# A change to a kernel

A Trainium2 kernel in raw Bass. Each change is traced through the code before it is run; then its result is given, and at the end why.

## The inputs

From the reference program:

~~~python
kernel_name = 'mk_adj_ffn_d2_adj_r2_e56d70'
~~~

The reference program's inputs, by name, type and shape:

~~~text
x: float32 [32, 256, 128]
adj: float32 [32, 256, 256]
L0_gnn_W1: float32 [5, 128, 256]
L0_gnn_b1: float32 [5, 256]
L0_gnn_W2: float32 [5, 256, 128]
L0_gnn_b2: float32 [5, 128]
L0_gnn_fusion_w: float32 [5]
L0_ffn_U_i: float32 [128, 128]
L0_ffn_V_i: float32 [128, 128]
L0_ffn_b_i: float32 [128]
L0_ffn_U_f: float32 [128, 128]
L0_ffn_V_f: float32 [128, 128]
L0_ffn_b_f: float32 [128]
L0_ffn_U_c: float32 [128, 128]
L0_ffn_V_c: float32 [128, 128]
L0_ffn_b_c: float32 [128]
L0_ffn_U_o: float32 [128, 128]
L0_ffn_V_o: float32 [128, 128]
L0_ffn_b_o: float32 [128]
L1_gnn_W: float32 [128, 128]
L1_gnn_b: float32 [128]
L1_gnn_alpha: float32 [1]
L1_ffn_gamma: float32 [128]
L1_ffn_beta: float32 [128]
L1_ffn_Wr: float32 [128, 8]
L1_ffn_br: float32 [8]
L1_ffn_W1: float32 [8, 128, 256]
L1_ffn_b1: float32 [8, 256]
L1_ffn_W2: float32 [8, 256, 128]
L1_ffn_b2: float32 [8, 128]
~~~

## The kernel

This version passes the check below. Parts that the changes do not touch are left out, as marked.

~~~python
from contextlib import ExitStack
import concourse.bass as bass
from concourse import mybir
F32 = mybir.dt.float32
F32R = mybir.dt.float32r
BF16 = mybir.dt.bfloat16
F16 = mybir.dt.float16
U32 = mybir.dt.uint32
ALU = mybir.AluOpType
ACT = mybir.ActivationFunctionType
AXX = mybir.AxisListType.X
P = 128
B, T, D = 32, 256, 128
HID = 256
E = 8
GROUPS = [list(range(25)), [0, 1, 2, 3, 4, 5, 6, 7, 8], [0, 9, 10, 11, 12, 13, 14],
          [6, 7, 8, 12, 13, 14], [3, 4, 5, 9, 10, 11]]
NG = len(GROUPS)
NN = 25
OFF = [sum(len(g) for g in GROUPS[:i]) for i in range(NG + 1)]
NP = OFF[-1]
NTILE = -(-NN * B // P)
TT = P // B
STEPS = 8
NGRP = T // STEPS
XPAD = 2
NX = XPAD + T // TT + 4
LN_EPS = 1e-5
SC = 1024.0
LAG = 3
NB2 = B // 2
C_ID = 0
C_SEL = C_ID + P
C_M5 = C_SEL + NP
C_MASK = C_M5 + NG
C_IOTA = C_MASK + 2 * NP
C_ONES = C_IOTA + E
C_SELE = C_ONES + P
C_N = C_SELE + E * P
def runs(nodes):
    out = []
    for j, n in enumerate(nodes):
        if out and out[-1][1] + out[-1][2] == n:
            out[-1][2] += 1
        else:
            out.append([j, n, 1])
    return [tuple(r) for r in out]
RUNS = [(g, j, n, k) for g in range(NG) for j, n, k in runs(GROUPS[g])]
HCHUNKS = [(0, 0, 16), (0, 16, 32)] + [(g, 0, 32) for g in range(1, NG)]
def build(nc, io):
    x_in, adj_in, out = io["x"], io["adj"], io["out"]
    with ExitStack() as ctx:
        def sb(name, shape, dt=F32, where=None):
            return (where or ctx).enter_context(nc.sbuf_tensor(name, shape, dt))
        def psum(name, shape, dt=F32, where=None):
            return (where or ctx).enter_context(nc.psum_tensor(name, shape, dt))
        def sem(name):
            return ctx.enter_context(nc.semaphore(name))
        ln_nodes_d = nc.dram_tensor("ln_nodes_d", (NTILE * P, D), F32, kind="Internal").ap()
        x2_d = nc.dram_tensor("x2_d", ((NGRP + 1) * STEPS * B, D), F32, kind="Internal").ap()
        y_d = nc.dram_tensor("y_d", ((NGRP + 1) * STEPS * B, D), F32, kind="Internal").ap()
        const = sb("const", [P, C_N])
        ident = const[:, C_ID:C_ID + P]
        ones = const[:, C_ONES:C_ONES + P]
        iota8 = const[:, C_IOTA:C_IOTA + E]
        adjT = sb("adjT", [P, B, 2, T])
# ... lines 67 to 71 left out
        NV = 2 * NG + NG + 2 + 2 * E
# ... lines 73 to 78 left out
        brow = sb("brow", [3, 4, P], BF16)
        ones3 = sb("ones3", [3, 2 * P], BF16)
        sel_e = sb("sel_e", [3 * E, E, P], BF16)
        identb = sb("identb", [P, P], BF16)
        alpha = sb("alpha", [P, 1])
# ... lines 84 to 87 left out
        with ExitStack() as rec:
            X = sb("X", [P, NX, D], where=rec)
            us = sb("us", [P, 3, P], where=rec)
            vp = [sb(f"vp{i}", [P, 3, P], BF16, where=rec) for i in range(3)]
            adjn = [sb(f"adjn{i}", [P, 2, T], where=rec) for i in range(2)]
            adjs = sb("adjs", [P, 2, T], where=rec)
            junk = sb("junk", [P, T], where=rec)
            S = sb("S", [P, 2, B, 2], where=rec)
            GC = sb("GC", [P, B, 2], where=rec)
            tanh_c = sb("tanh_c", [P, B], where=rec)
# ... lines 98 to 100 left out
            xbuf = sb("xbuf", [P, STEPS * B], where=rec)
            x2s, ys = sb("x2s", [P, 2, D], where=rec), sb("ys", [P, 2, D], where=rec)
            st_x, mv_x, rs_x = sb("st_x", [P, 2, 6], where=rec), sb("mv_x", [P, 2, 2], where=rec), sb("rs_x", [P, 2], where=rec)
# ... lines 104 to 109 left out
            V = sb("V", [P, 3, P], where=pre)
            U = sb("U", [P, 3, P], where=pre)
# ... lines 112 to 126 left out
            def carve(parts, *shape):
                n = 1
                for k in shape:
                    n *= k
                a = arena[0:parts, used[0]:used[0] + n]
                used[0] += n
                names = "abc"[:len(shape)]
                return a.rearrange(f"p ({' '.join(names)}) -> p {' '.join(names)}", **dict(zip(names[1:], shape[1:])))
            XA = carve(NN, B, D)
# ... lines 136 to 138 left out
            Z = carve(P, B, NP)
# ... lines 140 to 145 left out
            R = St[0:NN]
            O = Z
# ... lines 148 to 153 left out
        def pair(name, shape, dt=F32):
            return [sb(f"{name}{i}", shape, dt) for i in range(2)]
# ... lines 156 to 177 left out
        PB = [psum(f"pb{i}", [P, 512]) for i in range(8)]
# ... lines 179 to 187 left out
        (io_ps, g_ps, gates_ready, cell_ready, tanh_ready, h1_ready, h32_ready, h2_ready, hc_ready,
         xn_ready, xT_ps, xbuf_ready, hT_ps, x2_ready, x2_stored, y_stats, y_aggr, y_rstd, y_ready, y_stored,
         deg_ready, degs_ready, dinv_ready, diag_ready, a_scaled, aT_ps, adjT_ready, x_stats, x_aggr, x_rstd, y_vareps, x_vareps) = (
            sem(n) for n in (
            "io_ps", "g_ps", "gates_ready", "cell_ready", "tanh_ready", "h1_ready", "h32_ready", "h2_ready", "hc_ready",
            "xn_ready", "xT_ps", "xbuf_ready", "hT_ps", "x2_ready", "x2_stored", "y_stats", "y_aggr", "y_rstd",
            "y_ready", "y_stored", "deg_ready", "degs_ready", "dinv_ready", "diag_ready", "a_scaled", "aT_ps",
            "adjT_ready", "x_stats", "x_aggr", "x_rstd", "y_vareps", "x_vareps"))
        adj_loaded = [sem(f"adj_loaded{i}") for i in range(2)]
        (ht_ps, hts_ready, c_ps, x3_ready, m_stats, m_aggr, m_vareps, m_rstd, xh_ready, xhT_ps, xnT_ready, xhi_ready,
# ... lines 198 to 209 left out
        adj_v = adj_in.rearrange("b (c n) m -> n b c m", c=2)
        g_bank, io_bank = [PB[0], PB[1]], [PB[2], PB[3]]
        io_v = [p[:].rearrange("p (q n) -> p q n", q=2) for p in io_bank]
        def bc(ap, shape):
            return ap.to_broadcast(shape)
        def scan_flat(t):
            return t.rearrange("p b k -> p (b k)")
        nodes = lambda a: a[STEPS * B:, :].rearrange("(c m b) d -> m c (b d)", c=2, b=B)
        y_nodes, x2_nodes = nodes(y_d), nodes(x2_d)
        out_v = out.rearrange("b (c n) d -> n b c d", c=2)
        def iterations(eng, body):
            body(0, 0, 0)
            with eng.Fori(0, NB2 // 2 - 1) as it:
                body(it * 2 + 1, 1, it)
                body(it * 2 + 2, 0, it + 1)
            body(NB2 - 1, 1, NB2 // 2 - 1)
        CC = PB[7][:, 0:2 * B].rearrange("p (b k) -> p b k", k=2)
        block = ctx.enter_context(nc.Block())
        @block.sync
        def _(sp):
            for s in range(TT):
                sp.dma_start(X[s * B:(s + 1) * B, XPAD:XPAD + NTILE, :], x_tok[s, :, 0:NTILE, :]).then_inc(ld_x, 16)
            sp.dma_start(adj25[:], adj_in[:, 0:NN, 0:NN].rearrange("b n m -> n b m")).then_inc(ld_adj25, 16)
            sp.dma_start(const[:], io["consts"]).then_inc(ld_const, 16)
            sp.wait_ge(ln_nodes_ready, 1)
            sp.dma_start(ln_nodes_d.rearrange("(n p) d -> p n d", p=P), lnx[:]).then_inc(ln_nodes_stored, 16)
            sp.wait_ge(ln_nodes_stored, 16)
            sp.dma_start(XA, ln_nodes_d[0:NN * B, :].rearrange("(t b) d -> t b d", b=B)).then_inc(XA_loaded, 16)
            sp.dma_start(aW1[:], io["L0_gnn_W1"].rearrange("g d h -> d g h")).then_inc(ld_wa, 16)
            sp.dma_start(aW2[:], io["L0_gnn_W2"].rearrange("g (c h) d -> h g c d", c=2)).then_inc(ld_wa, 16)
            for s in range(TT):
                sp.dma_start(X[s * B:(s + 1) * B, XPAD + NTILE:XPAD + T // TT, :], x_tok[s, :, NTILE:, :]).then_inc(ld_x, 16)
            for i in range(2):
                sp.dma_start(adjn[i][:], adj_v[:, i]).then_inc(adj_loaded[i], 16)
            def group(G, k, more):
                sp.wait_ge(x2_ready, G + 1)
                sp.dma_start(x2_v[:, bass.ds(G * 2, 2), :], x2s[:]).then_inc(x2_stored, 16)
                sp.wait_ge(y_ready, G + 1)
                sp.dma_start(y_v[:, bass.ds(G * 2, 2), :], ys[:]).then_inc(y_stored, 16)
                if more:
                    sp.wait_ge(a_scaled, G + 1)
                    sp.dma_start(adjn[k][:], adj_v[:, bass.ds(G + 2, 1)].rearrange("n o c m -> n (o c) m")).then_inc(adj_loaded[k], 16)
            with sp.Fori(0, NGRP // 2 - 1) as it:
                for k in range(2):
                    group(it * 2 + k, k, True)
            for k in range(2):
                group(NGRP - 2 + k, k, False)
            group(NGRP, 0, False)
            sp.wait_ge(x2_stored, 16 * (NGRP + 1) + 1)
            sp.wait_ge(y_stored, 16 * (NGRP + 1) + 1)
            def load(f, par):
                sp.dma_start(yr[par][:], y_nodes[:, :, bass.ds(f * (2 * D), 2 * D)]).then_inc(cd_loaded[par], 16)
                sp.dma_start(x2r[par][:], x2_nodes[:, :, bass.ds(f * (2 * D), 2 * D)]).then_inc(cd_loaded[par], 16)
            def store(o, par):
                sp.wait_ge(out_ready, o + 1)
                sp.dma_start(out_v[:, bass.ds(o * 2, 2)], outb[par][:]).then_inc(out_stored[par], 16)
            def iteration(j, par, h):
                if not (isinstance(j, int) and j == NB2 - 1):
                    if not isinstance(j, int) or j + 2 < NB2:
                        sp.wait_ge(ht_ps, j + 1)
                        sp.wait_ge(x3_ready, j + 1)
                        load(j + 2, par)
                if not isinstance(j, int) or j > 0:
                    store(j - 1, 1 - par)
            sp.wait_ge(adjT_ready, 2 * NGRP)
            for f in range(2):
                load(f, f)
            iteration(0, 0, 0)
            with sp.Fori(0, NB2 // 2 - 2) as it:
                iteration(it * 2 + 1, 1, it)
                iteration(it * 2 + 2, 0, it + 1)
# ... lines 281 to 284 left out
            for par in range(2):
                sp.wait_ge(out_stored[par], 16 * NB2 // 2 + 1)
        @block.gpsimd
        def _(pool):
            count = [0]
            def link(ins):
                count[0] += 1
                ins.then_inc(pool_chain, 1)
                pool.wait_ge(pool_chain, count[0])
# ... lines 294 to 310 left out
            tp.memset(h2[:], 0.0).then_inc(h2_ready, 1)
            tp.memset(x2s[:, 0, 0:1], 0.0).then_inc(x2_stored, 1)
            tp.memset(ys[:, 0, 0:1], 0.0).then_inc(y_stored, 1)
            tp.memset(X[:, 0:XPAD, :], 0.0).then_inc(state_ready, 1)
            tp.memset(X[:, XPAD + T // TT:, :], 0.0).then_inc(state_ready, 1)
# ... lines 316 to 338 left out
            link(tp.tensor_copy(ones3[:, P:2 * P], ones[0:3, :]))
            tp.tensor_copy(identb[:], ident).then_inc(setup_ready, 1)
            pool.wait_ge(ld_wb, 16 * len(experts))
            link(tp.tensor_copy(b2p[:, 0, :], b2st[:]))
# ... lines 343 to 352 left out
            def y_power(G):
                pool.wait_ge(y_aggr, G + 1)
                pw(ve_y[:], mv_y[:, :, 1], eps2[:], ALU.add).then_inc(y_vareps, 1)
                pool.wait_ge(y_vareps, G + 1)
                pw(rs_y[:], ve_y[:], mhalf[:], ALU.pow).then_inc(y_rstd, 1)
            with pool.Fori(0, NGRP // 2) as it:
                for k in range(2):
                    G = it * 2 + k
                    pool.wait_ge(degs_ready, G + 1)
                    pw(dinv[:], degs[:], mhalf[:], ALU.pow)
                    pw(sdiag[:], degs[:], bc(alpha[:, 0:1], [P, 2]), ALU.mult).then_inc(dinv_ready, 1)
                    y_power(G)
                    pool.wait_ge(x_aggr, G + 1)
# ... lines 366 to 375 left out
            def m_power(f):
                pool.wait_ge(m_aggr, f + 1)
                pw(ve_m[:], mv_m[:, :, 1], eps4[:], ALU.add).then_inc(m_vareps, 1)
                pool.wait_ge(m_vareps, f + 1)
                pw(rs_m[:], ve_m[:], half4[:], ALU.pow).then_inc(m_rstd, 1)
            def keep_x3(f, par, fh):
                pool.wait_ge(out_stored[par], fh * 16 + 1)
                pw(outb[par][:], x3[par][:], bc(ones[:, 0:1].unsqueeze(2).unsqueeze(3), [P, 2, 2, D]), ALU.mult).then_inc(x3_copied, 1)
# ... lines 384 to 391 left out
        def _(pe):
# ... lines 393 to 396 left out
            for c in range(2):
                for b in range(16):
                    m = tr(PB[c][0:NN, b * NN:(b + 1) * NN], A1[:, c * 16 + b, :], ident[0:NN, 0:NN])
                m.then_inc(adjT25_ps, 1)
            pe.wait_ge(Dg_ready, 1)
            for c in range(4):
                mm(PB[2 + c][:, 0:8 * NP], ones[0:NN, :], scan_flat(Dg[:, 8 * c:8 * c + 8, :]), start=True, stop=True).then_inc(dbc_ps, 1)
            pe.wait_ge(ld_small, 16 * 10)
            tr(PB[6][:, 0:P], gw[:], ident)
            tr(PB[6][:, P:P + NV], vrows[:], ident[0:NV, 0:NV]).then_inc(gwT_ps, 1)
            pe.wait_ge(Apk_ready, len(RUNS))
            for c in range(2):
                if c == 1:
                    pe.wait_ge(gwT_sb, 1)
                for i in range(8):
                    q = 8 * c + i
                    m = mm(PB[7 - c][0:2 * NP, i * NP:(i + 1) * NP], scan_flat(Apk[:, 2 * q:2 * q + 2, :]), const[0:NN, C_SEL:C_SEL + NP], start=(i == 0), stop=True, skip_group_check=True)
                m.then_inc(bp_ps, 1)
            pe.wait_ge(XA_loaded, 16)
            for c in range(4):
# ... lines 417 to 419 left out
                for i in range(8):
                    b = 8 * c + i
                    m = mm(PB[c][:, i * NP:(i + 1) * NP], XA[:, b, :], R[:, b, :], start=(i == 0), stop=True, skip_group_check=True)
                m.then_inc(z_ps, 1)
            pe.wait_ge(ld_wa, 32)
# ... lines 425 to 427 left out
            for i in range(2 * len(HCHUNKS)):
# ... lines 429 to 431 left out
                n = len(GROUPS[g])
                mm(hb[i % 4][:, 0:(b1 - b0) * n], aW1[:, g, (i % 2) * P:(i % 2 + 1) * P], Z[:, b0:b1, OFF[g]:OFF[g + 1]], start=True, stop=True).then_inc(h_ps, 1)
            for i, (g, b0, b1) in enumerate(HCHUNKS):
                pe.wait_ge(h_act, i + 1)
# ... lines 436 to 439 left out
                for c in range(2):
                    m = mm(PB[2 + i % 2][:, 0:(b1 - b0) * n], aW2[:, g, c, :], Hh[:, c, b0:b1, OFF[g]:OFF[g + 1]], start=(c == 0), stop=(c == 1))
                m.then_inc(s_ps, 1)
            pe.wait_ge(s_ready, len(HCHUNKS))
            for c in range(4):
                for i in range(4):
                    q = 4 * c + i
                    m = tr(hb[c][0:2 * NP, i * P:(i + 1) * P], scan_flat(St[:, 2 * q:2 * q + 2, :]), ident)
                m.then_inc(sp_ps, 1)
            pe.wait_ge(bd_ready, 2)
            for c in range(4):
                pe.wait_ge(sp_ready, c + 1)
                bank = (PB[2], PB[3], PB[6], PB[7])[c]
                for i in range(4):
                    q = 4 * c + i
                    m = mm(bank[:, i * 2 * NP:(i + 1) * 2 * NP], Sp[:, q, :], scan_flat(Bd[:, q, :, :]), start=(i == 0), stop=True, skip_group_check=True)
                m.then_inc(z2_ps, 1)
            pe.wait_ge(fused_ready, 1)
            for i in range(NTILE):
                m = tr(PB[4 + i // 4][:, (i % 4) * P:(i % 4 + 1) * P], fused[:, i * TT:(i + 1) * TT, :].rearrange("p t b -> p (t b)"), ident)
                if i in (3, NTILE - 1):
                    m.then_inc(f_ps, 1)
            def x_transpose():
                for i in range(2):
                    m = tr(PB[4][:, i * P:(i + 1) * P], xn[:, i, :], ident)
                m.then_inc(xT_ps, 1)
            def x_gate(k, q):
                o = g_bank[k][:, 0:STEPS * B] if q == 2 else io_v[k][:, q, :]
                mm(o, us[:, q, :], xbuf[:], start=(q != 1), stop=False, skip_group_check=True)
            def biases(k):
                for q in range(3):
                    o = g_bank[k][:, 0:STEPS * B] if q == 2 else io_v[k][:, q, :]
                    mm(o, brow[:, q, :], ones3[:], start=False, stop=False, skip_group_check=True)
            pe.wait_ge(x1_ready, 2)
            pe.wait_ge(xn_ready, 1)
            x_transpose()
            pe.wait_ge(setup_ready, 1)
            pe.wait_ge(xbuf_ready, 1)
            for q in (0, 1, 2):
                x_gate(0, q)
            biases(0)
            pe.wait_ge(state_ready, 3)
            with pe.Fori(0, NGRP // 4) as it:
                for q4 in range(4):
                    G, k = it * 4 + q4, q4 % 2
                    for s in range(STEPS):
                        t = it * (4 * STEPS) + (q4 * STEPS + s)
                        cols = slice(s * B, (s + 1) * B)
                        def gate(q, p, h):
                            o = g_bank[k][:, cols] if q == 2 else io_v[k][:, q, cols]
                            return mm(o, vp[p][:, q, :], h[:], start=False, stop=True, skip_group_check=True)
                        pe.wait_ge(h1_ready, t + 1)
                        for q in (0, 1, 2):
                            for p in range(3):
                                gate(q, p, h1)
                        pe.wait_ge(h2_ready, t + 1)
                        for q in (0, 1):
                            for p in range(2):
                                m = gate(q, p, h2)
                        m.then_inc(io_ps, 1)
                        for p in range(2):
                            m = gate(2, p, h2)
                        m.then_inc(g_ps, 1)
                        if s == 0:
                            for i in range(2):
                                m = tr(PB[5][:, i * P:(i + 1) * P], hs[1 - k][:, i * P:(i + 1) * P], ident)
                            m.then_inc(hT_ps, 1)
                        if s == 1:
                            pe.wait_ge(xn_ready, G + 2)
                            x_transpose()
                        if s in (3, 4, 5):
                            if s == 3:
                                pe.wait_ge(xbuf_ready, G + 2)
                            x_gate(1 - k, s - 3)
                        if s == 7:
                            biases(1 - k)
                        if s == 6:
                            pe.wait_ge(a_scaled, G + 1)
                            for c in range(2):
                                for n in range(2):
                                    m = tr(PB[6][:, c * T + n * P:c * T + (n + 1) * P], adjs[:, n, c * P:(c + 1) * P], ident)
                            m.then_inc(aT_ps, 1)
            pe.wait_ge(h2_ready, T + 1)
            for i in range(2):
                m = tr(PB[5][:, i * P:(i + 1) * P], hs[1][:, i * P:(i + 1) * P], ident)
            m.then_inc(hT_ps, 1)
            H = [[PB[0], PB[1]], [PB[2], PB[3]]]
            yT_b, wbc_b, fa, fb = PB[4], PB[5], PB[6], PB[7]
            def aggregate(f, par, fh):
                pe.wait_ge(cd_loaded[par], fh * 32 + 32)
                for bb in range(2):
                    for c in range(2):
                        m = mm(fa[:, bb * T:(bb + 1) * T], yr[par][:, c, bb * D:(bb + 1) * D],
                               adjT[:, bass.ds(f * 2 + bb, 1), c, :].rearrange("p o n -> p (o n)"),
                               start=(bb == 0 and c == 0), stop=(c == 1), skip_group_check=True)
                m.then_inc(ht_ps, 1)
            def project(f):
                for i in range(4):
                    mm(fb[:, i * P:(i + 1) * P], ones3[:, 0:P], brow[:, 3, :], start=(i == 0), stop=False, skip_group_check=True)
                pe.wait_ge(hts_ready, f + 1)
                for i in range(4):
                    m = mm(fb[:, i * P:(i + 1) * P], hts[:, i * P:(i + 1) * P], gnn_wT[:], start=False, stop=True, skip_group_check=True)
                m.then_inc(c_ps, 1)
            def normed_transpose(f):
                pe.wait_ge(xh_ready, f + 1)
                for i in range(4):
                    m = tr(fa[:, i * P:(i + 1) * P], xh[:, i, :], ident)
                m.then_inc(xhT_ps, 1)
            def logits(f):
                pe.wait_ge(xnT_ready, f + 1)
                for i in range(4):
                    m = mm(fb[:, i * E:(i + 1) * E], xnT[:, i * P:(i + 1) * P], wr[:], start=(i == 0), stop=True, skip_group_check=True)
                m.then_inc(logits_ps, 1)
            def weights_transpose(f):
                pe.wait_ge(wp_ready, f + 1)
                for i in range(4):
                    m = mm(fb[0:3 * E, i * P:(i + 1) * P], wp[:, i, :, :].rearrange("p k e -> p (k e)"), identb[:], start=(i == 0), stop=True, skip_group_check=True)
                m.then_inc(wT_ps, 1)
            def layer1(n, e, par):
                if n is not None:
                    pe.wait_ge(gelu_ready, n)
                for c in range(2):
                    for k, (w, x) in enumerate(((w1hi, xhi), (w1lo, xhi), (w1hi, xlo))):
                        m = mm(H[e % 2][c][:], w[:, e, c * P:(c + 1) * P], x[par][:], start=(k == 0), stop=(k == 2))
                m.then_inc(l1_ps, 1)
            def weight_rows(n, e, par):
                if n is not None:
                    pe.wait_ge(gw_ready, n)
                mm(wbc_b[:], sel_e[:, e, :], wT[par][:], start=True, stop=True).then_inc(wbc_ps, 1)
            def layer2(n, e, par):
                if e == 0:
                    for i in range(3):
                        mm(yT_b[:], b2p[:, i, :], wT[par][:], start=(i == 0), stop=False, skip_group_check=True)
                pe.wait_ge(glo_ready, n + 1)
                k = 0
                for c in range(2):
                    for w, g in ((w2hi, ghi), (w2lo, ghi), (w2hi, glo)):
                        k += 1
                        m = mm(yT_b[:], w[:, e, c, :], g[e % 4][:, c, :], start=False, stop=(e == E - 1 and k == 6), skip_group_check=True)
                m.then_inc(l2_ps, 1)
            def out_transpose(o):
                pe.wait_ge(yT_ready, o + 1)
                for i in range(4):
                    m = tr(fb[:, i * P:(i + 1) * P], yTs[:, i * P:(i + 1) * P], ident)
                m.then_inc(yo_ps, 1)
            pe.wait_ge(adjT_ready, 2 * NGRP)
            pe.wait_ge(x2_ready, NGRP + 1)
            aggregate(0, 0, 0)
# ... lines 588 to 630 left out
        def _(act):
            av = nc.scalar.activation
            bsrc = ("L0_ffn_b_i", "L0_ffn_b_o", "L0_ffn_b_c", "L1_gnn_b")
            small = [(V[:, q, :], io[n]) for q, n in enumerate(("L0_ffn_V_i", "L0_ffn_V_o", "L0_ffn_V_c"))]
# ... lines 635 to 638 left out
            more = [(fw[:], io["L0_gnn_fusion_w"].partition_broadcast(P)),
# ... lines 640 to 644 left out
                    (gw[:], io["L1_gnn_W"]),
                    (alpha[:], io["L1_gnn_alpha"].partition_broadcast(P)),
                    (wr[:], io["L1_ffn_Wr"]),
                    (br[:], io["L1_ffn_br"].partition_broadcast(P))]
            for dst, src in more:
                act.dma_start(dst, src).then_inc(ld_small, 16)
            act.wait_ge(dgs_ready, 1)
            av(dgr[:], dgs[:], ACT.Sqrt).then_inc(dgr_ready, 1)
            act.wait_ge(exp_in, 1)
            av(fe[:], fw[:], ACT.Exp, bias=fmax[:, 0:1], accum_out=fs[:]).then_inc(exp_out, 1)
            for c in range(4):
                act.wait_ge(dbc_ps, c + 1)
                av(scan_flat(Dbc[:, 8 * c:8 * c + 8, :]), PB[2 + c][:, 0:8 * NP], ACT.Copy).then_inc(dbc_sb, 1)
            act.wait_ge(gwT_ps, 1)
            av(gnn_wT[:], PB[6][:, 0:P], ACT.Copy)
            av(vcols[:], PB[6][:, P:P + NV], ACT.Copy).then_inc(gwT_sb, 1)
            act.wait_ge(gwT_sb, 1)
            act.wait_ge(ld_wb, 16 * 6)
            av(w1hi[:], wst[:].rearrange("p (e h) -> p e h", e=E), ACT.Copy).then_inc(whi_ready, 1)
            av(w2hi[:], w2st[:], ACT.Copy).then_inc(whi_ready, 1)
            hb = [PB[4], PB[5], PB[0], PB[1]]
            for i in range(0, 2 * len(HCHUNKS), 2):
                g, b0, b1 = HCHUNKS[i // 2]
                n = len(GROUPS[g])
                act.wait_ge(h_ps, i + 1)
                av(Hh[:, 0, b0:b1, OFF[g]:OFF[g + 1]], hb[i % 4][:, 0:(b1 - b0) * n].rearrange("p (b n) -> p b n", n=n),
                   ACT.Relu, bias=ab1[:, g, 0:1]).then_inc(h_act, 1)
            for c in range(4):
                act.wait_ge(sp_ps, c + 1)
                av(Sp[:, 4 * c:4 * c + 4, :].rearrange("p q d -> p (q d)"), hb[c][0:2 * NP, :], ACT.Copy).then_inc(sp_ready, 1)
            act.wait_ge(z2_ready, 4)
            act.wait_ge(gate_ready, 1)
            for g in range(NG):
                n = len(GROUPS[g])
                dst = fused[:, 0:NN, :].rearrange("p t b -> p b t") if g == 0 else O[:, :, OFF[g]:OFF[g + 1]]
                av(dst, Z2[:, :, OFF[g]:OFF[g + 1]], ACT.Relu, scale=gwt[:, g:g + 1], bias=gb2[:, g:g + 1]).then_inc(relu_ready, 1)
            def x_evacuate():
                return av(xbuf[:], PB[4][:, 0:STEPS * B], ACT.Copy)
            act.wait_ge(xT_ps, 1)
            x_evacuate().then_inc(xbuf_ready, 1)
            act.wait_ge(state_ready, 3)
            act.wait_ge(split_ready, 1)
            with act.Fori(0, NGRP // 4) as it:
                for q4 in range(4):
                    G, k = it * 4 + q4, q4 % 2
                    for s in range(STEPS):
                        t = it * (4 * STEPS) + (q4 * STEPS + s)
                        cols = slice(s * B, (s + 1) * B)
                        act.wait_ge(io_ps, t + 1)
                        av(S[:, :, :, 1], io_v[k][:, :, cols], ACT.Sigmoid, scale=1 / SC)
                        act.wait_ge(g_ps, t + 1)
                        av(GC[:, :, 0], g_bank[k][:, cols], ACT.Tanh, scale=1 / SC).then_inc(gates_ready, 1)
                        act.wait_ge(cell_ready, t + 1)
                        av(tanh_c[:], CC[:, :, 1], ACT.Tanh).then_inc(tanh_ready, 1)
                        if s == 0:
                            act.wait_ge(adj_loaded[k], it * 32 + (q4 // 2 * 16 + 16))
                            av(junk[:], adjn[k][:, 0, :], ACT.Copy, accum_out=deg[:, 0:1])
                        if s == 2:
                            act.wait_ge(xT_ps, G + 2)
                            x_evacuate().then_inc(xbuf_ready, 1)
                        if s == 1:
                            av(junk[:], adjn[k][:, 1, :], ACT.Copy, accum_out=deg[:, 1:2]).then_inc(deg_ready, 1)
                        if s in (6, 7):
                            c = s - 6
                            act.wait_ge(aT_ps, G + 1)
                            av(junk[:, 0:1], ident[:, 0:1], ACT.Copy)
                            av(adjT[:, bass.ds(G, 1), c, :].rearrange("p o n -> p (o n)"), PB[6][:, c * T:(c + 1) * T], ACT.Copy,
                               scale=dinv[:, c:c + 1]).then_inc(adjT_ready, 1)
            def aggregate_evacuate(f):
                act.wait_ge(ht_ps, f + 1)
                av(hts[:], PB[6][:], ACT.Copy).then_inc(hts_ready, 1)
            def scaled_evacuate(f, par):
                act.wait_ge(xhT_ps, f + 1)
                av(xnT[:], PB[6][:], ACT.Identity, scale=gamma, bias=beta).then_inc(xnT_ready, 1)
                av(xhi[par][:], PB[6][:], ACT.Identity, scale=gamma, bias=beta).then_inc(xhi_ready, 1)
            def router_tanh(f):
                act.wait_ge(dif_ready, f + 1)
                av(th[:], dif[:], ACT.Tanh, scale=0.5).then_inc(th_ready, 1)
            def weights_evacuate(f, par):
                act.wait_ge(wT_ps, f + 1)
                av(wT[par][:], PB[7][0:3 * E, :], ACT.Copy).then_inc(wT_ready, 1)
            def upper_half(n, e, ring=True):
                if ring:
                    act.wait_ge(l2_ps, n - 3)
                act.wait_ge(gw_ready, n + 1)
                av(ghi[e % 4][:], Gw[e % 2][:], ACT.Copy).then_inc(ghi_ready, 1)
            def y_evacuate(o):
                act.wait_ge(l2_ps, o * E + E)
                av(yTs[:], PB[4][:], ACT.Copy).then_inc(yT_ready, 1)
            aggregate_evacuate(0)
            scaled_evacuate(0, 0)
            router_tanh(0)
            weights_evacuate(0, 0)
            def iteration(j, par, h):
                first, last = (isinstance(j, int) and j == q for q in (0, NB2 - 1))
                f, fpar = j + 1, 1 - par
                for e in range(E):
# ... lines 742 to 745 left out
                    for c in range(2):
                        a = av(Gl[e % 2][:, c, :], PB[2 * (e % 2) + c][:], ACT.Gelu, bias=eb1[:, e, c:c + 1])
                    a.then_inc(gelu_ready, 1)
                    if not (first and e < 1):
# ... lines 750 to 763 left out
        def _(dve):
            v = nc.vector
            count = [0]
            def link(ins):
                count[0] += 1
                ins.then_inc(chain, 1)
                dve.wait_ge(chain, count[0])
            dve.wait_ge(ld_x, 16 * TT)
            for i in range(NTILE):
                ins = v.bn_stats(st_a[:, i, :], X[:, XPAD + i, :])
            link(ins)
            for i in range(NTILE):
# ... lines 776 to 778 left out
            for i in range(NTILE):
                ins = v.tensor_scalar(lnx[:, i, :], X[:, XPAD + i, :], mv_a[:, i, 0:1], rs_a[:, i:i + 1], ALU.subtract, ALU.mult)
            ins.then_inc(ln_nodes_ready, 1)
            dve.wait_ge(ld_adj25, 16)
# ... lines 783 to 811 left out
            link(v.tensor_reduce(fmax[:], fw[:], AXX, ALU.max))
            v.tensor_scalar(fmax[:], fmax[:], -1.0, None, ALU.mult).then_inc(exp_in, 1)
            for c in range(2):
                dve.wait_ge(bp_ps, c + 1)
# ... lines 816 to 824 left out
            dve.wait_ge(whi_ready, 1)
            v.tensor_tensor(w1lo[:], wst[:].rearrange("p (e h) -> p e h", e=E), w1hi[:].bitcast(F32), ALU.subtract)
            dve.wait_ge(gwT_sb, 1)
            hb = [PB[4], PB[5], PB[0], PB[1]]
# ... lines 829 to 839 left out
            dve.wait_ge(whi_ready, 2)
            v.tensor_tensor(w2lo[:], w2st[:], w2hi[:].bitcast(F32), ALU.subtract)
            dve.wait_ge(exp_out, 1)
            link(v.reciprocal(fr[:], fs[:]))
            link(v.tensor_scalar(gwt[:], fe[:], fr[:, 0:1], None, ALU.mult))
            v.tensor_tensor(gb2[:], gwt[:], ab2, ALU.mult).then_inc(gate_ready, 1)
            v.tensor_scalar(alpha[:], alpha[:], 1e-10, None, ALU.max)
            for c in range(4):
                dve.wait_ge(z2_ps, c + 1)
# ... lines 849 to 861 left out
            for G in range(2):
                dve.wait_ge(x1_ready, 1)
                for i in range(2):
                    ins = v.bn_stats(st_x[:, i, :], X[:, XPAD + 2 * G + i, :])
                link(ins)
                for i in range(2):
                    ins = v.bn_aggr(mv_x[:, i, :], st_x[:, i, :])
                ins.then_inc(var_first, 1)
                dve.wait_ge((rstd_first, x_rstd)[G], 1)
                if G == 0:
                    for i in range(2):
                        ins = v.tensor_scalar(xn[:, i, :], X[:, XPAD + i, :], mv_x[:, i, 0:1], rs_x[:, i:i + 1], ALU.subtract, ALU.mult)
                    ins.then_inc(xn_ready, 1)
                    dve.wait_ge(xn_ready, 1)
            dve.wait_ge(x1_ready, 2)
            dve.wait_ge(ld_x, 32 * TT)
            dve.wait_ge(state_ready, 3)
            dve.wait_ge(tiny_ready, 3)
            dve.wait_ge(xT_ps, 1)
            def y_norm(G):
                for i in range(2):
                    ins = v.tensor_scalar(ys[:, i, :], x2s[:, i, :], mv_y[:, i, 0:1], rs_y[:, i:i + 1], ALU.subtract, ALU.mult)
                ins.then_inc(y_ready, 1)
            def h_scaled_add(G, i):
                return v.scalar_tensor_tensor(out=x2s[:, i, :], in0=PB[5][:, i * P:(i + 1) * P], scalar=1 / SC,
                                              in1=X[:, bass.ds(G * 2 + i, 1), :].rearrange("p o d -> p (o d)"), op0=ALU.mult, op1=ALU.add)
            def fill(G, k, s, it):
                def x_tile(i):
                    return X[:, bass.ds(G * 2 + (4 + i), 1), :].rearrange("p o d -> p (o d)")
                if s == 0:
                    dve.wait_ge(x_rstd, G + 1)
                    for i in range(2):
                        ins = v.tensor_scalar(xn[:, i, :], x_tile(i), mv_x[:, i, 0:1], rs_x[:, i:i + 1], ALU.subtract, ALU.mult)
                    ins.then_inc(xn_ready, 1)
                if s == 1:
                    dve.wait_ge(hT_ps, G + 1)
                    dve.wait_ge(x2_stored, G * 16 + 1)
                    h_scaled_add(G, 0)
                    h_scaled_add(G, 1).then_inc(x2_ready, 1)
                if s == 2:
                    dve.wait_ge(deg_ready, G + 1)
                    v.scalar_tensor_tensor(out=degs[:], in0=deg[:], scalar=0.0, in1=deg[:], op0=ALU.is_equal, op1=ALU.add).then_inc(degs_ready, 1)
                    dve.wait_ge(x2_ready, G + 1)
                    for i in range(2):
                        ins = v.bn_stats(st_y[:, i, :], x2s[:, i, :])
                    ins.then_inc(y_stats, 1)
                if s in (3, 4):
                    c = s - 3
                    if s == 3:
                        dve.wait_ge(y_stats, G + 1)
                        dve.wait_ge(dinv_ready, G + 1)
                    a = adjn[k][:, c, c * P:(c + 1) * P]
                    ins = v.scalar_tensor_tensor(out=a, in0=ident, scalar=sdiag[:, c:c + 1], in1=a, op0=ALU.mult, op1=ALU.add)
                    if s == 4:
                        ins.then_inc(diag_ready, 1)
                if s == 3:
                    for i in range(2):
                        ins = v.bn_aggr(mv_y[:, i, :], st_y[:, i, :])
                    ins.then_inc(y_aggr, 1)
                if s == 4:
                    dve.wait_ge(y_stored, G * 16 + 1)
                    dve.wait_ge(y_rstd, G + 1)
                    y_norm(G)
                if s == 5:
                    dve.wait_ge(diag_ready, G + 1)
                    for c in range(2):
                        ins = v.tensor_scalar(adjs[:, c, :], adjn[k][:, c, :], dinv[:, c:c + 1], None, ALU.mult)
                    ins.then_inc(a_scaled, 1)
                if s == 6:
                    for i in range(2):
                        ins = v.bn_stats(st_x[:, i, :], x_tile(i + 2))
                    ins.then_inc(x_stats, 1)
                if s == 7:
                    dve.wait_ge(x_stats, G + 1)
                    v.memset(tick[:, 0:1], 0.0)
                    for i in range(2):
                        ins = v.bn_aggr(mv_x[:, i, :], st_x[:, i, :])
                    ins.then_inc(x_aggr, 1)
            with dve.Fori(0, NGRP // 4) as it:
                for q4 in range(4):
                    G, k = it * 4 + q4, q4 % 2
                    for s in range(STEPS):
                        t = it * (4 * STEPS) + (q4 * STEPS + s)
                        cols = slice(s * B, (s + 1) * B)
                        dve.wait_ge(hc_ready, t + 1)
                        dve.wait_ge(gates_ready, t + 2)
                        v.tensor_tensor_scan(scan_flat(CC), scan_flat(S[:, 0]), scan_flat(GC[:]), 0.0, ALU.mult, ALU.add).then_inc(cell_ready, 1)
                        dve.wait_ge(tanh_ready, t + 1)
                        v.scalar_tensor_tensor(out=h1[:], in0=S[:, 1, :, 1], scalar=SC, in1=tanh_c[:], op0=ALU.mult, op1=ALU.mult).then_inc(h1_ready, 1)
                        v.scalar_tensor_tensor(out=hs[k][:, cols], in0=S[:, 1, :, 1], scalar=SC, in1=tanh_c[:], op0=ALU.mult, op1=ALU.mult).then_inc(h32_ready, 1)
                        dve.wait_ge(h32_ready, t + 1)
                        v.tensor_tensor(h2[:], hs[k][:, cols], h1[:], ALU.subtract).then_inc(h2_ready, 1)
                        v.scalar_tensor_tensor(out=GC[:, :, 1], in0=hs[k][:, cols], scalar=1 / SC, in1=CC[:, :, 1], op0=ALU.mult, op1=ALU.mult).then_inc(hc_ready, 1)
                        fill(G, k, s, it)
# ... lines 956 to 960 left out
            for i in range(2):
                ins = v.bn_stats(st_y[:, i, :], x2s[:, i, :])
            link(ins)
            for i in range(2):
                ins = v.bn_aggr(mv_y[:, i, :], st_y[:, i, :])
            ins.then_inc(y_aggr, 1)
            dve.wait_ge(y_rstd, NGRP + 1)
            dve.wait_ge(y_stored, NGRP * 16 + 1)
            y_norm(NGRP)
            ROUTER_LINKS = 11
            def residual(f, par, fh):
                dve.wait_ge(cd_loaded[par], fh * 32 + 32)
                if not isinstance(f, int) or f >= 2:
                    dve.wait_ge(x3_copied, f - 1)
                dve.wait_ge(c_ps, f + 1)
                v.tensor_tensor(x3[par][:], PB[7][:].rearrange("p (b c d) -> p b c d", b=2, c=2),
                                x2r[par][:].rearrange("p c (b d) -> p b c d", b=2), ALU.add).then_inc(x3_ready, 1)
            def statistics(f, par):
                dve.wait_ge(x3_ready, f + 1)
                v.memset(tick_m[:], 0.0)
                for i in range(4):
                    ins = v.bn_stats(st_m[:, i, :], x3[par][:, i // 2, i % 2, :])
                ins.then_inc(m_stats, 1)
                dve.wait_ge(m_stats, f + 1)
                v.memset(tick_m[:], 0.0)
                for i in range(4):
                    ins = v.bn_aggr(mv_m[:, i, :], st_m[:, i, :])
                ins.then_inc(m_aggr, 1)
            def normalise(f, par):
                dve.wait_ge(m_rstd, f + 1)
                for i in range(4):
                    ins = v.tensor_scalar(xh[:, i, :], x3[par][:, i // 2, i % 2, :], mv_m[:, i, 0:1], rs_m[:, i:i + 1], ALU.subtract, ALU.mult)
                ins.then_inc(xh_ready, 1)
            def halves(f, par):
                dve.wait_ge(xhi_ready, f + 1)
                v.tensor_tensor(xlo[par][:], xnT[:], xhi[par][:].bitcast(F32), ALU.subtract).then_inc(xlo_ready, 1)
            def route(f, part):
                done = [0 if part == 0 else 4]
                def rlink(ins):
                    done[0] += 1
                    ins.then_inc(router_chain, 1)
                    dve.wait_ge(router_chain, f * ROUTER_LINKS + done[0])
                if part == 0:
# ... lines 1004 to 1008 left out
                    rlink(ins)
                    v.tensor_tensor(dif[:], top[:, :, 0], top[:, :, 1], ALU.subtract).then_inc(dif_ready, 1)
                    for i in range(4):
                        ins = v.max_index(top_i[:, i, :], top[:, i, :], lg[:, i, :])
# ... lines 1013 to 1027 left out
            def weighted(n, e, ring):
                if ring:
                    dve.wait_ge(glo_ready, n - 1)
                dve.wait_ge(wbc_ps, n + 1)
                dve.wait_ge(gelu_ready, n + 1)
                v.tensor_tensor(Gw[e % 2][:], Gl[e % 2][:], bc(PB[5][:].unsqueeze(1), [P, 2, 4 * P]), ALU.mult).then_inc(gw_ready, 1)
            def lower_half(n, e):
                dve.wait_ge(ghi_ready, n + 1)
                v.tensor_tensor(glo[e % 4][:], Gw[e % 2][:], ghi[e % 4][:].bitcast(F32), ALU.subtract).then_inc(glo_ready, 1)
            def out_add(o, par, oh):
                dve.wait_ge(x3_copied, o + 1)
                dve.wait_ge(yo_ps, o + 1)
                v.tensor_tensor(outb[par][:], PB[7][:].rearrange("p (b c d) -> p b c d", b=2, c=2), outb[par][:], ALU.add).then_inc(out_ready, 1)
# ... lines 1041 to 1088 left out
_INS = ["x", "adj", "L0_gnn_W1", "L0_gnn_b1", "L0_gnn_W2", "L0_gnn_b2", "L0_gnn_fusion_w",
# ... lines 1090 to 1092 left out
def kernel(**inputs):
    import numpy as np
    import concourse.bacc as bacc
    from concourse.bass_utils import run_bass_kernel_spmd
    nc = bacc.Bacc("TRN2", target_bir_lowering=False, num_devices=1)
    arrays = {f"in_{n}": np.ascontiguousarray(inputs[n]) for n in _INS}
    arrays["in_consts"] = constants()
    io = {n[3:]: nc.dram_tensor(n, a.shape, F32, kind="ExternalInput").ap() for n, a in arrays.items()}
    io["out"] = nc.dram_tensor("out", (B, T, D), F32, kind="ExternalOutput").ap()
    build(nc, io)
    return run_bass_kernel_spmd(nc, [arrays], core_ids=[0]).results[0]["out"]
~~~

## The check

Each version is built for the chip and then run in the instruction-level simulator with its race detector on. The run must end, and the outputs must be finite and agree with the reference within bounds. A version can fail by a data race, a semaphore race, a deadlock, NaN or inf, wrong values, a read of memory that it has not written, or a refusal by the build. The simulator fills memory that was never written with NaN and refuses most reads of bytes that still belong to an earlier tile.

## Change 1, to the kernel above

~~~diff
--- before.py
+++ after.py
@@ -247,7 +247,7 @@
                 sp.wait_ge(y_ready, G + 1)
                 sp.dma_start(y_v[:, bass.ds(G * 2, 2), :], ys[:]).then_inc(y_stored, 16)
                 if more:
-                    sp.wait_ge(a_scaled, G + 1)
+                    sp.wait_ge(a_scaled, G * 2 + 2)
                     sp.dma_start(adjn[k][:], adj_v[:, bass.ds(G + 2, 1)].rearrange("n o c m -> n (o c) m")).then_inc(adj_loaded[k], 16)
             with sp.Fori(0, NGRP // 2 - 1) as it:
                 for k in range(2):
@@ -463,21 +463,21 @@
                 for i in range(2):
                     m = tr(PB[4][:, i * P:(i + 1) * P], xn[:, i, :], ident)
                 m.then_inc(xT_ps, 1)
-            def x_gate(k, q):
-                o = g_bank[k][:, 0:STEPS * B] if q == 2 else io_v[k][:, q, :]
-                mm(o, us[:, q, :], xbuf[:], start=(q != 1), stop=False, skip_group_check=True)
             def biases(k):
                 for q in range(3):
                     o = g_bank[k][:, 0:STEPS * B] if q == 2 else io_v[k][:, q, :]
-                    mm(o, brow[:, q, :], ones3[:], start=False, stop=False, skip_group_check=True)
+                    mm(o, brow[:, q, :], ones3[:], start=(q != 1), stop=False, skip_group_check=True)
+            def x_gate(k, q):
+                o = g_bank[k][:, 0:STEPS * B] if q == 2 else io_v[k][:, q, :]
+                mm(o, us[:, q, :], xbuf[:], start=False, stop=False, skip_group_check=True)
             pe.wait_ge(x1_ready, 2)
             pe.wait_ge(xn_ready, 1)
             x_transpose()
             pe.wait_ge(setup_ready, 1)
             pe.wait_ge(xbuf_ready, 1)
+            biases(0)
             for q in (0, 1, 2):
                 x_gate(0, q)
-            biases(0)
             pe.wait_ge(state_ready, 3)
             with pe.Fori(0, NGRP // 4) as it:
                 for q4 in range(4):
@@ -511,13 +511,13 @@
                             if s == 3:
                                 pe.wait_ge(xbuf_ready, G + 2)
                             x_gate(1 - k, s - 3)
-                        if s == 7:
+                        if s == 2:
                             biases(1 - k)
-                        if s == 6:
-                            pe.wait_ge(a_scaled, G + 1)
+                        if s in (6, 7):
+                            n = s - 6
+                            pe.wait_ge(a_scaled, G * 2 + (n + 1))
                             for c in range(2):
-                                for n in range(2):
-                                    m = tr(PB[6][:, c * T + n * P:c * T + (n + 1) * P], adjs[:, n, c * P:(c + 1) * P], ident)
+                                m = tr(PB[6][:, c * T + n * P:c * T + (n + 1) * P], adjs[:, n, c * P:(c + 1) * P], ident)
                             m.then_inc(aT_ps, 1)
             pe.wait_ge(h2_ready, T + 1)
             for i in range(2):
@@ -684,6 +684,7 @@
             x_evacuate().then_inc(xbuf_ready, 1)
             act.wait_ge(state_ready, 3)
             act.wait_ge(split_ready, 1)
+            av(tanh_c[:], alpha[:, 0:1].to_broadcast([P, B]), ACT.Sigmoid)
             with act.Fori(0, NGRP // 4) as it:
                 for q4 in range(4):
                     G, k = it * 4 + q4, q4 % 2
@@ -705,11 +706,13 @@
                         if s == 1:
                             av(junk[:], adjn[k][:, 1, :], ACT.Copy, accum_out=deg[:, 1:2]).then_inc(deg_ready, 1)
                         if s in (6, 7):
-                            c = s - 6
-                            act.wait_ge(aT_ps, G + 1)
+                            n = s - 6
+                            act.wait_ge(aT_ps, G * 2 + (n + 1))
                             av(junk[:, 0:1], ident[:, 0:1], ACT.Copy)
-                            av(adjT[:, bass.ds(G, 1), c, :].rearrange("p o n -> p (o n)"), PB[6][:, c * T:(c + 1) * T], ACT.Copy,
-                               scale=dinv[:, c:c + 1]).then_inc(adjT_ready, 1)
+                            for c in range(2):
+                                a = av(adjT[:, bass.ds(G, 1), c, n * P:(n + 1) * P].rearrange("p o n -> p (o n)"), PB[6][:, c * T + n * P:c * T + (n + 1) * P], ACT.Copy,
+                                       scale=dinv[:, c:c + 1])
+                            a.then_inc(adjT_ready, 1)
             def aggregate_evacuate(f):
                 act.wait_ge(ht_ps, f + 1)
                 av(hts[:], PB[6][:], ACT.Copy).then_inc(hts_ready, 1)
@@ -878,10 +881,11 @@
             dve.wait_ge(state_ready, 3)
             dve.wait_ge(tiny_ready, 3)
             dve.wait_ge(xT_ps, 1)
+            def y_norm_tile(i):
+                return v.tensor_scalar(ys[:, i, :], x2s[:, i, :], mv_y[:, i, 0:1], rs_y[:, i:i + 1], ALU.subtract, ALU.mult)
             def y_norm(G):
-                for i in range(2):
-                    ins = v.tensor_scalar(ys[:, i, :], x2s[:, i, :], mv_y[:, i, 0:1], rs_y[:, i:i + 1], ALU.subtract, ALU.mult)
-                ins.then_inc(y_ready, 1)
+                y_norm_tile(0)
+                y_norm_tile(1).then_inc(y_ready, 1)
             def h_scaled_add(G, i):
                 return v.scalar_tensor_tensor(out=x2s[:, i, :], in0=PB[5][:, i * P:(i + 1) * P], scalar=1 / SC,
                                               in1=X[:, bass.ds(G * 2 + i, 1), :].rearrange("p o d -> p (o d)"), op0=ALU.mult, op1=ALU.add)
@@ -898,6 +902,7 @@
                     dve.wait_ge(x2_stored, G * 16 + 1)
                     h_scaled_add(G, 0)
                     h_scaled_add(G, 1).then_inc(x2_ready, 1)
+                    v.bn_stats(st_x[:, 0, :], x_tile(2))
                 if s == 2:
                     dve.wait_ge(deg_ready, G + 1)
                     v.scalar_tensor_tensor(out=degs[:], in0=deg[:], scalar=0.0, in1=deg[:], op0=ALU.is_equal, op1=ALU.add).then_inc(degs_ready, 1)
@@ -921,16 +926,15 @@
                 if s == 4:
                     dve.wait_ge(y_stored, G * 16 + 1)
                     dve.wait_ge(y_rstd, G + 1)
-                    y_norm(G)
+                    y_norm_tile(0)
                 if s == 5:
+                    y_norm_tile(1).then_inc(y_ready, 1)
                     dve.wait_ge(diag_ready, G + 1)
-                    for c in range(2):
-                        ins = v.tensor_scalar(adjs[:, c, :], adjn[k][:, c, :], dinv[:, c:c + 1], None, ALU.mult)
-                    ins.then_inc(a_scaled, 1)
+                if s in (5, 6):
+                    c = s - 5
+                    v.tensor_scalar(adjs[:, c, :], adjn[k][:, c, :], dinv[:, c:c + 1], None, ALU.mult).then_inc(a_scaled, 1)
                 if s == 6:
-                    for i in range(2):
-                        ins = v.bn_stats(st_x[:, i, :], x_tile(i + 2))
-                    ins.then_inc(x_stats, 1)
+                    v.bn_stats(st_x[:, 1, :], x_tile(3)).then_inc(x_stats, 1)
                 if s == 7:
                     dve.wait_ge(x_stats, G + 1)
                     v.memset(tick[:, 0:1], 0.0)
~~~

### Trace

1. Hunks.
- SP `group`: the wait becomes `a_scaled >= G*2+2` before reloading `adjn[k]`.
- PE prologue: `biases` takes `start=(q != 1)` and runs first; `x_gate` gets `start=False`. Banks PB[0..3].
- PE loop: `biases(1-k)` moves from s=7 to s=2; the PB[6] transposes split over s=6,7 by `n`; `a_scaled`, `aT_ps` count twice per group.
- ACT prologue: new Sigmoid reading `alpha`, writing `tanh_c`.
- ACT loop: PB[6] evacuation split by `n`, four copies per group into `adjT`, wait `aT_ps >= G*2+n+1`.
- DVE: `y_norm` split into `y_norm_tile`; `bn_stats` into `st_x[:,0]` moves to s=1; `y_norm_tile(1)` to s=5; `adjs` scaling split over s=5,6; `st_x[:,1]` stays at s=6.

2. Counts. `a_scaled` gains 1 at s=5 and 1 at s=6: after G=0 it is 2, after G=31 it is 64. PE waits 1,2 (G=0), 33,34 (G=16), 63,64 (G=31); SP waits 2 for G=0, 60 for G=29. `aT_ps` gains one per s in (6,7), and ACT waits the same numbers. `adjT_ready` still gains 2 per group, 64 = `2 * NGRP`. All thresholds are reachable exactly.

3. Cycles? PE after gate t=8G+7 waits for `a_scaled >= 2G+2`, given in DVE fill s=6, which comes before `h1_ready` of s=7. ACT at s=7 waits for `aT_ps`, issued by PE right after gate s=7. DVE s=5 raises `y_ready` without a wait on SP. No cycle forms.

4. Accumulation flags. `biases(k)`: q=0 starts `io_bank[k]`, clearing the bank's bits; q=1 has `start=False` and overwrites columns 256..511 where bits are clear; q=2 starts `g_bank[k]`. `x_gate` at s=3,4,5 adds, then the gates of the next group add. `ones3[:]` is 256 wide, matching `STEPS * B`. The Trainium skill, "PSUM — Partial Sum Buffer", allows this idiom for disjoint columns. Values hold.

5. Does `biases(1-k)` at s=2 overwrite bank 1-k while ACT still reads it? The last reads are the Sigmoid and Tanh of t=8G-1. `biases` follows `pe.wait_ge(h1_ready, t + 1)` for t=8G+2, which follows `gates_ready` for later steps on ACT. Those reads are long finished. In the prologue `biases(0)` sits behind the same `setup_ready` and `xbuf_ready` waits.

6. PB[6], bytes per partition. PE n=0 writes columns 0..127 and 256..383; n=1 writes 128..255 and 384..511. All lie in one 2 KiB bank, all 128 partitions. ACT at s=6 reads the n=0 columns after `aT_ps >= 2G+1`. PE at s=7 writes the n=1 columns. Is the write ordered after the read?
- PE's s=7 transposes follow `wait_ge(h1_ready, 8G+8)`, `wait_ge(h2_ready, 8G+8)`, `wait_ge(a_scaled, 2G+2)`.
- The loop's DVE waits `gates_ready >= t+2` while ACT increments once per step, so one increment comes from lines left out. For `h2_ready` the seed is printed: `tp.memset(h2[:], 0.0).then_inc(h2_ready, 1)`. With that seed, `h2_ready >= t+1` is met by DVE step t-1. `h1_ready` must be offset the same way, since gate t feeds DVE step t.

7. Step 3 therefore needs correction: gate t waits on DVE step t-1, not step t. Redone for cycles: PE after gate s=7 waits on DVE fill s=6, which needs only ACT step 6's gates and tanh; ACT's s=6 copy needs PE's n=0 transposes, which need DVE fill s=5. Still no cycle. Step 5 redone: `biases` after gate 8G+2 follows DVE step 8G+1, hence `gates_ready` of ACT step 8G+1, well past step 8G-1.

8. Step 6 continued with G=0.
- ACT step t=6: Sigmoid, Tanh (`gates_ready`), `av(tanh_c[:], ...).then_inc(tanh_ready, 1)`, then `act.wait_ge(aT_ps, 1)`, then the two copies out of PB[6], then `adjT_ready`.
- DVE step t=6: waits `tanh_ready >= 7`, raises `h1_ready`, `h2_ready` to 8, then fill s=6 raises `a_scaled` to 2.
- PE t=7: waits 8, 8, then `a_scaled >= 2`, then writes PB[6].
Everything PE knows of ACT ends at `tanh_ready` of step 6, which precedes the PB[6] copies in ACT's stream. PE has no `adjT_ready` wait in the loop. `gates_ready` of step 7 does follow the copies, but PE sees it only at gate t=8. So nothing orders ACT's reads of PB[6] columns 0..127, 256..383 against PE's writes to columns 128..255, 384..511. The Trainium skill, "PSUM — Partial Sum Buffer", states that two engines on one bank × quadrant collide even at disjoint columns. This is a bank conflict, present in every group, the first at G=0.

9. Across groups: ACT's s=7 copies of group G against PE's n=0 writes at s=6 of G+1. PE by then has seen DVE step 8G+13, behind many later ACT increments. That side is ordered. `dinv` read by ACT at s=7 is rewritten by Pool after `degs_ready` of G+1, which follows `deg_ready` from ACT at s=1 of G+1; closed.

10. New Sigmoid reading `alpha`. `alpha` is loaded under `ld_small` and rewritten by `v.tensor_scalar(alpha[:], alpha[:], 1e-10, None, ALU.max)` on DVE, with no increment, just after `gate_ready`. ACT has passed `act.wait_ge(z2_ready, 4)` and `act.wait_ge(xT_ps, 1)`. `xT_ps` follows `pe.wait_ge(xn_ready, 1)`, raised by a DVE instruction later than the `alpha` write, with `link` waits between. The read is thus ordered after the write. `tanh_c` is next written by ACT at t=0 after `cell_ready`, which follows `gates_ready` from a later ACT instruction; DVE reads it only after `tanh_ready`. SBUF in, SBUF out, fp32; how the builder treats a broadcast input to an activation, the Trainium skill does not say.

11. `st_x[:,0]` written at s=1. The previous reader is `bn_aggr` at s=7 of G-1; between them DVE passes `dve.wait_ge(x_rstd, G + 1)` and its own `h32_ready` waits. For G=0 the prologue `bn_aggr` precedes `link`-free code but `dve.wait_ge(x_rstd, 1)` follows it through Pool. `x_tile(2)` index G*2+6, at most 68 < NX = 70. The reader at s=7 waits `x_stats`, raised later at s=6.

12. `ys`: both tiles are written after `y_stored >= 16G+1`; `y_ready` comes after tile 1 at s=5. `mv_y`, `rs_y` are rewritten no sooner than s=3 of G+1. `adjs[:,1]` at s=6 is read by PE at s=7; the rewrite at s=6 of G+1 follows gates issued after those transposes. SP reloads `adjn[k]` only after both scalings. None of these opens a gap.

13. The lines that seed `h1_ready` and `gates_ready` are left out; the offset rests on the printed `h2` seed and the data flow.

14. Weighing. Counts, flags and the DVE moves close. One fault stands: PE's s=7 transposes into PB[6] and ACT's s=6 copies out of PB[6] share a bank with no ordering, in every group from G=0. The forecast is a data race by PSUM bank conflict; a pass would need the detector to judge by bytes or by timing only.

Verdict before the run: it fails with a data race (chance of passing: 17 in 100).

### Result

The version failed with a data race.

~~~text
PsumBankConflict: PSUM bank conflict (core 0): PE WRITE(pb6) and the earlier Activation READ(pb6) both use PSUM bank 6, partitions 0-31, and nothing orders them: the earlier instruction is Activation instruction #74 and engine PE is only synchronized with Activation instructions through #71.
Prior Instruction I-2295 : ACT Activation out=[dt.float32@adjT_set:R[Activation_tmp_2293][[16384, 128], [1, 128]]] in=[dt.float32@pb6_set+256:[[512, 128], [1, 128]], 0, dt.float32@dinv_set+1:[[2, 128], [1, 1]], 0] func=ActivationFunctionType.Copy  update:S[adjT_ready]++1
Current Instruction I-792 :  PE Matmult wait:S[a_scaled]>=R[PE_tmp_789] out=[dt.float32@pb6_set+128:[[512, 128], [1, 128]]] in=[dt.float32@const_set:[[1452, 128], [1, 128]], dt.float32@adjs_set+256:[[512, 128], [1, 128]]] start_tensor_calc=True stop_tensor_calc=True is_transpose=True tile_size=(128, 128) tile_position=(0, 0) 
~~~

## Trying a fix

Step 8 of the trace found this fault. Activation #74 is the s=6 copy of pb6+256 (c=1, n=0), which raises adjT_ready. The PE write at pb6+128, from adjs+256, is the s=7 transpose (c=0, n=1), synchronized only through #71. PE needs adjT_ready at 2G+1 first.

~~~diff
--- before.py
+++ after.py
@@ -517,4 +517,6 @@
                             n = s - 6
                             pe.wait_ge(a_scaled, G * 2 + (n + 1))
+                            if n == 1:
+                                pe.wait_ge(adjT_ready, G * 2 + 1)
                             for c in range(2):
                                 m = tr(PB[6][:, c * T + n * P:c * T + (n + 1) * P], adjs[:, n, c * P:(c + 1) * P], ident)
~~~

The new wait orders both s=6 copies before the s=7 transposes; adjT_ready counts 2G+1 after the second copy. The next increment needs aT_ps from those transposes, so it follows the wait. ACT at s=6 needs only gates and transposes that PE has already issued, so no cycle forms. The s=6 transposes of the next group already follow later ACT steps. A second fault hidden behind this one, such as in the new Sigmoid or the moved statistics, remains the main risk. Chance of passing: 88 in 100.

The patched version passed the check.

The pass confirms that ordering TensorE's s=7 transposes after ScalarE's s=6 copies cures the fault; the patched version was not run on a chip. It gives up any overlap of the two and keeps the split. The forecast's "ACT at s=6 needs only gates and transposes that PE has already issued" is false: that step also waits for `cell_ready` from DVE. The 2G+1 count assumes no left-out increment of `adjT_ready`; the fault itself is printed in the message.

## Why change 1 failed

The rule comes from the message and from the Trainium skill, "PSUM — Partial Sum Buffer": two engines on one bank × quadrant need ordering even at disjoint columns. Before the change all four transposes preceded the single `aT_ps` increment, so within a group every read followed every write. If the accesses overlap on a chip (not run), the page gives `PSUM_COLLISION` and wrong reads into `adjT`.

The trace in hindsight. Step 8 decided it and holds, building on the one-step offset worked out in steps 6 and 7. Step 3 had the offset wrong: the `h1_ready` count that gate s=7 waits for is raised by DVE step 6 before fill s=6, not after it. Step 7 corrected this, and the finding of no cycle held. Step 6 inferred the seeds of `h1_ready` and `gates_ready` from left-out lines; the message fits that offset. Step 11 rested on left-out Pool lines for `x_rstd`. The patched version keeps the broadcast Sigmoid and the `st_x` move, so the doubts of steps 10 and 11 are settled for the build and the simulator. The doubt of step 14 was settled by the first run: the detector judges by bank. That the first conflict falls at G=0 is likely; the message does not print the group.

To carry over. When a batch of TensorE writes into one PSUM bank is split over steps so that evacuation starts between the parts, check that the later writes wait on the earlier reads, or go to another bank or to other 32-partition quadrants; disjoint columns do not separate them.
